# A change to a kernel

A Trainium2 kernel in raw Bass. Each change is traced through the code before it is run; then its result is given, and at the end why.

## The inputs

The reference program's inputs, by name, type and shape:

~~~text
x: float32 [2, 512, 128]
cond_1024: float32 [2, 128]
L0_cond_weight: float32 [128, 128]
L0_attn_w_qkv: float32 [384, 128]
L0_attn_w_out: float32 [128, 128]
L0_cond2_W_router: float32 [8, 256]
L0_cond2_router_bias: float32 [8]
L0_cond2_s_w1: float32 [2, 256, 128]
L0_cond2_s_w3: float32 [2, 256, 128]
L0_cond2_s_w2: float32 [2, 128, 256]
L0_cond2_r_w1: float32 [8, 128, 128]
L0_cond2_r_w2: float32 [8, 128, 128]
L0_ffn_W1: float32 [128, 32]
L0_ffn_b1: float32 [32]
L0_ffn_W2: float32 [32, 8]
L0_ffn_b2: float32 [8]
L0_ffn_Wa: float32 [8, 128, 512]
L0_ffn_Wb: float32 [8, 512, 128]
~~~

## The kernel

This version passes the check below. Parts that the changes do not touch are left out, as marked.

~~~python
import numpy as np
from contextlib import ExitStack
import concourse.bass as bass
from concourse import mybir
ALU = mybir.AluOpType
ACT = mybir.ActivationFunctionType
AX = mybir.AxisListType
F32 = mybir.dt.float32
F32R = mybir.dt.float32r
BF16 = mybir.dt.bfloat16
U32 = mybir.dt.uint32
P = 128
B, S, D = 2, 512, 128
NT = B * S
H, HD = 16, 8
HG = 4
NG = H // HG
GROUPS = B * NG
KB = S // P
VC = 2 * HD
PARTS = 3
TOP = HG * PARTS * HD
ROWS = TOP + 2 * HG
# ... lines 24 to 26 left out
BANK = 512
EXPERTS, SHARED, HID_S, HID_R = 8, 2, 256, 128
ZONES, TOPZ, DFF, RH = 8, 3, 512, 32
SPREAD_UNITS = [[(j, qb, i * 2 * P) for i, qb in enumerate(blocks)] for blocks in ((0, 1), (2,), (3,)) for j in range(HG)]
PAIRED_UNITS = [[(2 * h2 + i, 1, i * 2 * P) for i in range(2)] for h2 in range(2)]
PAIRED_UNITS += [[(j, qb, 0)] for qb in (2, 3) for j in range(HG)] + [[(j, 0, j * P) for j in range(HG)]]
MX_UNITS = [SPREAD_UNITS if n < 2 else PAIRED_UNITS for n in range(GROUPS)]
MX_LIST = [(n, u) for n in range(GROUPS) for u in range(len(MX_UNITS[n]))]
# ... lines 35 to 38 left out
FFN_UNITS = TOPZ * ZM
E_TOTAL = B * EXP_UNITS
UNITS = [u for b in range(B) for u in
# ... lines 42 to 48 stand in the diff
SLICES = 11
ST_ORDER = [("project", 0), ("project", 1)]
for _n in range(GROUPS):
    ST_ORDER += [("exp", _n, _u) for _u in range(STU)]
def units_to(n, u=0):
    return sum(len(x) for x in MX_UNITS[:n]) + u
# ... lines 55 to 62 stand in the diff
for _n in range(GROUPS):
    RING_ORDER += [("max", *_u) for _i in range(SLICES) for _u in max_units(_n, _i)]
RING_ORDER += [("out", 0), ("route", 0)]
AT = {
# ... lines 67 to 77 left out
    "exp 1": [10],
# ... lines 79 to 82 left out
    "turn sums": [2],
    "spread sums": [6],
    "project 1": [8],
    "route 1": [11],
    "zone hidden": [17, 29],
# ... lines 88 to 97 stand in the diff
ZSLOTS = 4
UP_COLS = SHARED * 2 * HID_S + EXPERTS * HID_R
DN_COLS = (SH_UNITS + EXPERTS) * D
C_ID, C_HEAD, C_MASK, C_END = 0, 128, 128 + HG, 256 + HG
S2 = S // 2
# ... lines 103 to 107 left out
def f32_of(ap):
    return ap.bitcast(F32)
def due(name, i):
    return [k for k, at_ in enumerate(AT[name]) if at_ == i]
def program(nc, io, scratch, out):
    ctx = ExitStack()
    with ctx:
        def sb(name, shape, dt=F32):
            return ctx.enter_context(nc.sbuf_tensor("t_" + name, shape, dt))
        def sem(name):
            return ctx.enter_context(nc.semaphore(name))
        psum = ctx.enter_context(nc.psum_tensor("psum", [P, 8, BANK], F32))
        ST, PV, QM = psum[:, 2:6, :], psum[:, 6, :], psum[:, 7, :]
        OUT, MISC = psum[:, 7, :], psum[:, 6, :]
# ... lines 122 to 127 left out
        xT = sb("xT", [P, NT])
# ... lines 129 to 136 left out
        stacked = sb("stacked", [P, 2 * GROUPS, S], F32R)
        v_all = sb("v_all", [P, (GROUPS * KB * HG + 1) * VC])
# ... lines 139 to 141 left out
        max_pad = [sb(f"max_pad{s}", [P, KB, P], BF16) for s in range(2)]
# ... lines 143 to 153 left out
        k_pad = [k_two[0][:], k_two[1][:], stacked[:, 8:12, :]]
# ... lines 155 to 160 left out
        w_mod = p1[:, 0, 0:B * D].rearrange("p (b o) -> p b o", b=B)
        turns = raw[:, 0:2 * S].rearrange("p (h t c) -> p h t c", h=2, t=2)
# ... lines 163 to 165 left out
        at = 2 * S + 6 * D
        xc = raw[:, at:at + B * S].rearrange("p (b t) -> p b t", b=B)
        rope_c, rope_s = [raw[:, at + B * S:at + B * S + S], o_sb[1][:]], [packed_sum[:], packed_out[:]]
        rope_t = [[t.rearrange("p (t c) -> p t c", t=2) for t in (c, s)] for c, s in zip(rope_c, rope_s)]
        roped = x1[:].rearrange("p (i t) -> p i t", i=2)
        qk_hi = dn_hi[:, 0:2 * S].rearrange("p (i t) -> p i t", i=2)
        qk_lo = dn_lo[:, 0:2 * S].rearrange("p (i t) -> p i t", i=2)
# ... lines 173 to 175 left out
        unrot = flat[1][:, 8:12, :]
# ... lines 177 to 206 left out
        euler = sb("euler", [P, KB, EXPERTS])
# ... lines 208 to 217 left out
        ones_row = sb("ones_row", [1, P])
# ... lines 219 to 221 left out
        def sum_of(i):
            return MISC if UNITS[i][:2] == ("zone", 1) else OUT
        zw_all = sb("zw_all", [P, B, TOPZ])
# ... lines 225 to 231 stand in the diff
            logits expneg gate_step gate_ready gateT_full gateT_copied
            up_full act_done silu_done h_ready hi_done lo_done down_done x2_ready x2_hi_ready x2_lo_ready
            x12_ready z_hid z_tanh z_logit z_step z_diff z_exp z_w z_bc z_all a_hi b_hi a_lo b_lo y_ready stored_y
            euler_ready gates_out""".split()
# ... lines 236 to 242 stand in the diff
         logits, expneg, gate_step, gate_ready, gateT_full, gateT_copied,
         up_full, act_done, silu_done, h_ready, hi_done, lo_done, down_done, x2_ready, x2_hi_ready, x2_lo_ready,
         x12_ready, z_hid, z_tanh, z_logit, z_step, z_diff, z_exp, z_w, z_bc, z_all, a_hi, b_hi, a_lo, b_lo, y_ready,
         stored_y, euler_ready, gates_out) = (sems[n] for n in names)
# ... lines 247 to 250 left out
        spilled = [sem(f"spilled_{x}") for x in "qk"]
        ld_stack = {n: [sem(f"ld_stack{x}{n}") for x in "qk"] for n in range(BY_PE, GROUPS)}
        stored = [sem(f"stored{s}") for s in range(2)]
        ld_gate = [sem(f"ld_gate{e}") for e in range(EXPERTS)]
        xc_ready = [sem(f"xc_ready{k}") for k in range(3)]
        ld_raw = [sem(f"ld_raw{k}") for k in range(len(SPLITS))]
        block = ctx.enter_context(nc.Block())
        def cols(b):
            return slice(b * S, (b + 1) * S)
# ... lines 260 to 268 left out
        def pair_of(i):
            r = i % RING
            return psum[:, 2 * r:2 * r + 2, :]
        def first_cond(h):
            return psum[:, 1 if h else 6, 0:S2]
# ... lines 274 to 280 stand in the diff
            if i in LO_POOL:
                return hidden[i % RING]
            return pair_of(i)[:, 1, :]
        laid_all = scratch[GROUPS + 1:].rearrange("n p t -> (n p) t")
        def laid_row(n, i):
            return (i * (GROUPS - BY_PE) + n - BY_PE) * TOP
        ones_dram = laid_all[laid_row(GROUPS, 1):laid_row(GROUPS, 1) + 2 * HG * HG, :]
        def laid(n, i):
            return laid_all[laid_row(n, i):laid_row(n, i) + TOP, :]
        def laid_parts(first, last, i):
            at = laid_row(first, i)
            return laid_all[at:at + (last - first) * TOP, :].rearrange("(x r) t -> x r t", r=PARTS)
        def spill(queue, first, last, i, done):
            b = first // NG
            q = slice(32 * (first - b * NG), 32 * (last - b * NG))
            parts = laid_parts(first, last, i)
            hi, lo = ((slice(0, 2), 2), (slice(0, 3, 2), 1))[i]
            queue.wait_ge(hi_ready, 4 * b + (i + 1 if b else 3 + i))
            queue.dma_start(parts[:, hi, :], f32_of(qk_hi[q, i, :]).unsqueeze(1).broadcast_to(
                [32 * (last - first), 2, S])).then_inc(done[i], 16)
            queue.wait_ge(lo_ready, 4 * b + (i + 1 if b else 3 + i))
            queue.dma_start(parts[:, lo, :], f32_of(qk_lo[q, i, :])).then_inc(done[i], 16)
        def head_rows(j):
            return slice(j * PARTS * HD, (j + 1) * PARTS * HD)
        def slot_of(*item):
            return 2 * (ST_ORDER.index(item) % 2)
# ... lines 307 to 311 left out
        def _(sp):
            sp.dma_start(cond[:], io["condT"]).then_inc(ld_cond, 16)
            sp.dma_start(xT[:, 0:S2], io["xT"][:, 0:S2]).then_inc(ld_xa, 16)
            sp.dma_start(xT[:, S2:S], io["xT"][:, S2:S]).then_inc(ld_xb, 16)
            sp.dma_start(turns[:, 0, :, :], io["rotary"][:, 0:S].rearrange("p (t c) -> p t c", t=2)).then_inc(ld_rota, 16)
            sp.dma_start(pattern, io["pattern"]).then_inc(ld_sel, 16)
            sp.dma_start(turns[:, 1, :, :], io["rotary"][:, S:2 * S].rearrange("p (t c) -> p t c", t=2)).then_inc(ld_rotb, 16)
            sp.dma_start(xT[:, cols(1)], io["xT"][:, cols(1)]).then_inc(ld_x1, 16)
            sp.dma_start(consts, io["consts"][:, 0:C_MASK]).then_inc(ld_const, 16)
            sp.dma_start(head_mask[:], io["head"]).then_inc(ld_head, 16)
            sp.wait_ge(causal_zero, 1)
# ... lines 323 to 330 left out
            def pad_k(n, pairs=(0, 1)):
# ... lines 332 to 334 left out
                for h2 in pairs:
                    if n < BY_PE:
                        sp.wait_ge(rep_copied, 3)
                    for j in (2 * h2, 2 * h2 + 1):
                        q = head_rows(j)
                        src = f32_of(stacked[q, n, 0:3 * P]) if n < BY_PE else laid(n, 1)[q, 0:3 * P]
                        sp.dma_start(f32_of(k_pad[s][q, j, 0:3 * P]), src).then_inc(k_padded[s][h2], 16)
# ... lines 342 to 344 left out
            def load_k(n):
                sp.dma_start(f32_of(stacked[0:TOP, n, :]), laid(n, 1)).then_inc(ld_stack[n][1], 16)
            def load_q(n):
                if n >= BUFS:
                    sp.wait_ge(st_full, (n - 2) * STU)
                sp.dma_start(f32_of(q_mov[n % BUFS][0:TOP, :]), laid(n, 0)).then_inc(ld_stack[n][0], 16)
# ... lines 351 to 353 left out
            def load_experts(k):
                c = slice(k * S, (k + 1) * S)
                if k == 0:
                    sp.wait_ge(v_ready, B)
                    sp.wait_ge(roped_ready, 6)
# ... lines 359 to 384 left out
            sp.dma_start(ones_dram, io["ones"]).then_inc(ones_out, 16)
            sp.wait_ge(ones_out, 16)
# ... lines 387 to 390 left out
            sp.wait_ge(spilled_1[0], 16 * SPILLS)
            sp.wait_ge(q1_zero, 1)
            pad_q(1)
            sp.wait_ge(spilled_1[1], 16 * SPILLS)
            load_k(1)
            sp.wait_ge(pads_zero, 1)
# ... lines 397 to 399 left out
            sp.wait_ge(spilled[1], 16 * SPILLS)
            load_k(2)
            sp.wait_ge(spilled[0], 16 * SPILLS)
            pad_q(2)
            sp.wait_ge(pads_zero, 2)
            pad_k(1)
            sp.wait_ge(k2_zero, 1)
# ... lines 407 to 409 left out
            for n in range(GROUPS):
                if n == 1:
                    for written in spilled:
                        sp.wait_ge(written, 2 * 16 * SPILLS)
# ... lines 414 to 454 left out
            for b in range(B):
                sp.wait_ge(y_ready, b + 1)
                sp.dma_start(out[:, cols(b)], y[:, b, :]).then_inc(stored_y, 16)
            sp.wait_ge(stored_y, 16 * B)
        @block.gpsimd
        def _(pool):
            G = nc.gpsimd
            G.memset(warm[:], 0.0).then_inc(pads_early, 1)
            G.memset(f32_of(sel[:, 0, :, :]), 0.0).then_inc(sel_zero, 1)
            G.memset(dexp[:], -0.5).then_inc(exp_set, 1)
            G.memset(causal[:, 0:S - P], 0.0).then_inc(causal_zero, 1)
            pool.wait_ge(ld_cond, 32)
            G.tensor_tensor(w_cond_sq, w_cond, w_cond, ALU.mult).then_inc(sq_ready, 1)
            pool.wait_ge(exp_set, 1)
            pool.wait_ge(dvar_ready, 1)
# ... lines 470 to 485 stand in the diff
                if k == UP_COLS // S:
                    for written in spilled:
# ... lines 488 to 499 stand in the diff
            def place_max(n):
                s = n % 2
# ... lines 502 to 504 left out
                else:
                    pool.wait_ge(pads_early, n + 2)
                G.tensor_copy(max_rows[s][:, :, :, 0], row_max[s][:]).then_inc(mhi_ready, 1)
                pool.wait_ge(mhi_ready, n + 1)
                G.tensor_tensor(max_rows[s][:, :, :, 1], row_max[s][:], max_rows[s][:, :, :, 0],
                                ALU.subtract).then_inc(m_ready, 1)
            def spread_last_queries(n):
                pool.wait_ge(qm_copied, n + 1)
                if n == 0:
                    pool.wait_ge(ld_head, 16)
                    pool.wait_ge(rep_copied, 4)
                else:
                    pool.wait_ge(st_full, STU * n)
                    pool.wait_ge(ld_stack[n][0], 16)
# ... lines 519 to 528 stand in the diff
                    if c == 1 and n + 1 < GROUPS:
                        place_max(n + 1)
                    for o in ((0,) if c < 2 else (0, 2 * P)):
                        tri = probs[n % 2][:, c, :, o:o + P]
# ... lines 533 to 549 stand in the diff
                if i == EXP_UNITS:
                    pool.wait_ge(x1_hi_ready, B)
                    G.tensor_tensor(x1_lo[:, 1, :], x1[:, cols(1)], f32_of(x1_hi[:, 1, :]),
                                    ALU.subtract).then_inc(x1_lo_ready, 1)
# ... lines 554 to 558 left out
                G.tensor_tensor(h_lo[i % SLOTS], hidden[i % RING], f32_of(h_hi[i % SLOTS]),
                                ALU.subtract).then_inc(lo_done, 1)
            for b in range(B):
                pool.wait_ge(x1_ready, b + 1)
                pool.wait_ge(x2_ready, b + 1)
                G.tensor_tensor(x12[:, b, :], x1[:, cols(b)], x2[:, b, :], ALU.add).then_inc(x12_ready, 1)
                pool.wait_ge(z_diff, b + 1)
                if b == 0:
                    pool.wait_ge(euler_ready, 1)
                G.tensor_tensor(zexp[:, b, :], euler[0:1, 0, 0:TOPZ], zdiff[:, b, :], ALU.pow).then_inc(z_exp, 1)
                for k in range(TOPZ):
                    z = b * TOPZ + k
                    w = zone_w[z % ZSLOTS]
                    zone = G.value_load(zidx[0:1, b, k:k + 1], min_val=0, max_val=ZONES - 1)
                    pool.wait_ge(a_hi, z + 1)
                    G.tensor_tensor(w[:, 1, :], zone_a[:, bass.ds(zone, 1), :], f32_of(w[:, 0, :]),
                                    ALU.subtract).then_inc(a_lo, 1)
                    G.tensor_copy(w[:, 2, :], zone_b[:, bass.ds(zone, 1), :]).then_inc(b_hi, 1)
                    pool.wait_ge(b_hi, z + 1)
                    G.tensor_tensor(w[:, 3, :], zone_b[:, bass.ds(zone, 1), :], f32_of(w[:, 2, :]),
                                    ALU.subtract).then_inc(b_lo, 1)
        @block.vector
        def _(dve):
            V = nc.vector
            V.memset(f32_of(q_pad[1][0:TOP]), 0.0).then_inc(q1_zero, 1)
            dve.wait_ge(ld_cond, 32)
            V.tensor_scalar(ys[:], cond[:], float(np.float32(1.0) / np.sqrt(np.float32(D))), None,
                            ALU.mult).then_inc(ys_ready, 1)
            dve.wait_ge(ys_ready, 1)
            V.tensor_tensor(ys_sq[:], ys[:], ys[:], ALU.mult).then_inc(ys_ready, 1)
            for b in range(B):
# ... lines 590 to 596 stand in the diff
            def half(h):
                return slice(h * S2, (h + 1) * S2)
            def rotate(i, h):
                dve.wait_ge(qk_ready, 2 * h + i + 1)
                V.tensor_tensor(rope_t[i][h], first_turn(i, h), turns[:, h, :, :],
                                ALU.mult).then_inc(rope_ready, 1)
            def add_turned(i, h):
                dve.wait_ge(rope_ready, 2 * h + i + 1)
                V.tensor_tensor(roped[:, i, half(h)], rope_t[i][h][:, 0, :], rope_t[i][h][:, 1, :],
                                ALU.add).then_inc(roped_ready, 1)
# ... lines 607 to 612 stand in the diff
                if u == 0 and n >= 2:
                    dve.wait_ge(m_ready, n - 1)
                dve.wait_ge(mx_full, units_to(n, u + 1))
                for j, qb, o in MX_UNITS[n][u]:
# ... lines 617 to 622 left out
            def place_first_max():
                s, n = 0, 0
                dve.wait_ge(mx_reduced, units_to(1))
                dve.wait_ge(pads_early, 2)
                V.tensor_copy(max_rows[s][:, :, :, 0], row_max[s][:]).then_inc(mhi_ready, 1)
                dve.wait_ge(mhi_ready, n + 1)
                V.tensor_tensor(max_rows[s][:, :, :, 1], row_max[s][:], max_rows[s][:, :, :, 0],
                                ALU.subtract).then_inc(m_ready, 1)
# ... lines 631 to 634 left out
            def normalise(b):
                rows = EARLY if b else P
                dve.wait_ge(packed, 32 * (b + 1))
                V.tensor_tensor(packed_out[0:rows, :], packed_out[0:rows, :], packed_sum[0:rows, :],
                                ALU.mult).then_inc(onorm_ready, 1)
# ... lines 640 to 645 left out
            def normalise_last():
                dve.wait_ge(spread_full, 1)
                V.tensor_tensor(o_sb[1][:], o_sb[1][:], MISC, ALU.mult).then_inc(last_norm, 1)
            def residual(b):
                dve.wait_ge(proj_ready, b + 1)
                bank = ring("out", 0) if b == 0 else MISC
                V.tensor_tensor(x1[:, cols(b)], bank, xT[:, cols(b)], ALU.add).then_inc(x1_ready, 1)
# ... lines 653 to 656 left out
            def x1_high(b):
                dve.wait_ge(x1_ready, b + 1)
                V.tensor_copy(x1_hi[:, b, :], x1[:, cols(b)]).then_inc(x1_hi_ready, 1)
            def x1_low(b):
                dve.wait_ge(x1_hi_ready, b + 1)
                V.tensor_tensor(x1_lo[:, b, :], x1[:, cols(b)], f32_of(x1_hi[:, b, :]),
                                ALU.subtract).then_inc(x1_lo_ready, 1)
# ... lines 664 to 710 left out
            def choose_zones(b):
# ... lines 712 to 715 left out
                V.tensor_scalar(zdiff[:, b, :], ztop[:, b, 0:TOPZ], ztop[:, b, 0:1], None,
                                ALU.subtract).then_inc(z_diff, 1)
            def weigh_zones(b):
# ... lines 719 to 721 left out
                V.tensor_scalar(zw[:, b, :], zexp[:, b, :], zinv[:, b:b + 1], None, ALU.mult).then_inc(z_w, 1)
# ... lines 723 to 726 left out
            def finish_hidden(i):
# ... lines 728 to 736 left out
                if kind == "shared":
                    if i:
                        dve.wait_ge(h_ready, i)
                    V.scalar_tensor_tensor(silu, act_out[r], 1.0, pair[:, 0, :], ALU.add,
                                           ALU.mult).then_inc(silu_done, 1)
                    n_silu[0] += 1
                    dve.wait_ge(silu_done, n_silu[0])
                    V.tensor_tensor(hidden_of(i), silu, pair[:, 1, :], ALU.mult).then_inc(h_ready, 1)
                else:
                    dve.wait_ge(ld_gate[w], 16 * (b + 1))
                    V.tensor_tensor(hidden_of(i), hidden_of(i), gate_of[w],
                                    ALU.mult).then_inc(h_ready, 1)
            def hidden_lo(i):
# ... lines 750 to 757 left out
                if UNITS[i][0] == "zone":
                    V.scalar_tensor_tensor(h_lo[i % SLOTS], hidden_of(i), weight_of(i), f32_of(h_hi[i % SLOTS]), ALU.mult,
                                           ALU.subtract).then_inc(lo_done, 1)
                else:
                    V.tensor_tensor(h_lo[i % SLOTS], hidden_of(i), f32_of(h_hi[i % SLOTS]), ALU.subtract).then_inc(lo_done, 1)
            def x2_low(b):
                dve.wait_ge(x2_hi_ready, b + 1)
                V.tensor_tensor(x2_lo[:, b, :], x2[:, b, :], f32_of(x2_hi[:, b, :]),
                                ALU.subtract).then_inc(x2_lo_ready, 1)
# ... lines 767 to 779 left out
                add_turned(i, 1)
            dve.wait_ge(ld_const, 32)
            for n, u in MX_LIST:
# ... lines 783 to 788 stand in the diff
                    normalise(0)
            dve.wait_ge(ld_small, 16)
# ... lines 791 to 830 left out
        def _(act):
# ... lines 832 to 836 left out
            act.wait_ge(q1_zero, 1)
            A.copy(k_pad[2][0:TOP], f32_of(q_pad[1][0:TOP])).then_inc(k2_zero, 1)
            def take_sel():
                q = slice(0, 32)
                act.wait_ge(sel_zero, 1)
                act.wait_ge(ld_sel, 16)
                A.copy(sel[q, 0, :, :], pattern.rearrange("p (t m) -> p t m", t=4)).then_inc(sel_ready, 1)
            def half(h):
                return slice(h * S2, (h + 1) * S2)
            def take_hi_half(i, h):
                act.wait_ge(roped_ready, 2 * h + i + 1)
                A.copy(qk_hi[:, i, half(h)], roped[:, i, half(h)]).then_inc(hi_ready, 1)
            def take_hi(i):
                act.wait_ge(roped_ready, 4 + i + 1)
                act.wait_ge(rep_ready, 2 * BY_PE + 2)
                for written in spilled:
                    act.wait_ge(written, 16 * SPILLS)
                A.copy(qk_hi[:, i, :], roped[:, i, :]).then_inc(hi_ready, 1)
            def place_q0(j, h):
                act.wait_ge(rep_ready, 2 * h + 1)
                if (j, h) == (0, 0):
                    act.wait_ge(ld_const, 32)
                A.activation(q_pad[0][0:TOP, j, half(h)], first_stack(0, h)[0:TOP, :], ACT.Identity,
                             scale=consts[0:TOP, C_HEAD + j:C_HEAD + j + 1]).then_inc(q0_placed, 1)
            def copy_k0(h):
                act.wait_ge(rep_ready, 2 * h + 2)
                A.copy(stacked[0:TOP, 0, half(h)], first_stack(1, h)[0:TOP, :]).then_inc(rep_copied, 1)
            def copy_q0(h):
                act.wait_ge(rep_ready, 2 * h + 1)
                A.copy(q_mov[0][0:TOP, half(h)], first_stack(0, h)[0:TOP, :]).then_inc(rep_copied, 1)
            def modulated(b, o, bank):
                act.wait_ge(cond_ready, 2 + b)
                act.wait_ge(dinv_ready, 1)
                A.activation(o, bank, ACT.Identity, scale=dinv[:, b:b + 1]).then_inc(xc_ready[1 + b], 1)
            def copy_v(b):
                act.wait_ge(v_ready, b + 1)
                if b == 0:
                    act.wait_ge(v_ones, 1)
                v_cols = v_all[:, 0:GROUPS * KB * HG * VC].rearrange("p (n k j c) -> p n k j c", n=GROUPS, k=KB, j=HG)
                for kb in range(KB):
                    A.copy(v_cols[:, b * NG:(b + 1) * NG, kb, :, 0:HD],
                           PV[:, kb * P:(kb + 1) * P].rearrange("p (g j d) -> p g j d", g=NG, j=HG)
                           ).then_inc(v_copied, 1)
            def copy_projection(i):
                act.wait_ge(qk_ready, 4 + 2 * i + 2)
                at_ = slot_of("project", i)
                A.copy(unrot[:, 2 * i:2 * i + 2, :], ST[:, at_:at_ + 2, :]).then_inc(pj_copied, 1)
            def exp(n, u):
                s = n % 2
                c, h2 = divmod(u, 2)
                act.wait_ge(st_full, STU * n + u + 1)
                if n >= 2 and u == 0:
                    act.wait_ge(pv_full, n - 1)
                if n == 1 and u == 4:
                    act.wait_ge(roped_ready, 6)
                at_ = slot_of("exp", n, u)
                if c < 2:
                    w = S - c * P
                    o, scores = probs[s][:, c, 2 * h2:2 * h2 + 2, 0:w], ST[:, at_:at_ + 2, 0:w]
                elif h2 == 0:
                    o = probs[s][:, 2, :, 0:2 * P]
                    scores = ST[:, at_:at_ + 2, :].rearrange("p b (j q) -> p (b j) q", j=2)
                else:
                    o = probs[s][:, 2, :, 2 * P:3 * P]
                    scores = ST[:, at_, :].rearrange("p (j q) -> p j q", j=HG)
                A.activation(o, scores, ACT.Exp, scale=float(1.0 / np.sqrt(np.float32(HD)))).then_inc(exp_done, 1)
            def copy_qm(n):
                act.wait_ge(qm_full, n + 1)
                A.copy(q_mov[n % BUFS][TOP:ROWS, :], qm_bank(n)[TOP:ROWS, :]).then_inc(qm_copied, 1)
# ... lines 906 to 910 left out
            def x1_high(b):
                act.wait_ge(x1_ready, b + 1)
                A.copy(x1_hi[:, b, :], x1[:, cols(b)]).then_inc(x1_hi_ready, 1)
# ... lines 914 to 947 left out
            def gates_t_copy(b):
                act.wait_ge(gateT_full, b + 1)
                act.wait_ge(stored[0], 16 * (GROUPS // 2))
                A.copy(gate_rows[b], psum[0:KB * EXPERTS, 7 - b, 0:P]).then_inc(gateT_copied, 1)
# ... lines 952 to 977 left out
            def split_high(k):
                hi, lo, c, at_ = chunks[k]
                act.wait_ge(ld_raw[k], 16)
                if k == UP_COLS // S:
                    for written in spilled:
                        act.wait_ge(written, 2 * 16 * SPILLS)
# ... lines 984 to 1000 left out
            modulated(1, xc[:, 1, :], psum[:, 2, :])
            copy_q0(1)
            spill(act, 2, NG, 1, spilled)
# ... lines 1004 to 1006 left out
            copy_projection(0)
            copy_qm(0)
# ... lines 1009 to 1028 stand in the diff
                    exp_of_minus_logits(0)
                exp(n, 5)
                if (n, 2) in SPLITS:
# ... lines 1032 to 1036 left out
            for i in range(1, N_UNITS):
# ... lines 1038 to 1051 left out
                for _ in due("exp 1", i):
# ... lines 1053 to 1058 left out
        def _(pe):
            T = nc.tensor
            pe.wait_ge(pads_early, 1)
            def keep_warm(times, bank=psum[:, 0, :]):
                for _ in range(times):
                    T.matmul(bank, warm[:, 0:P], warm[:], start=True, stop=True)
            keep_warm(WARM)
            pe.wait_ge(ys_ready, 2)
            pe.wait_ge(sq_ready, 1)
            T.matmul(QM[:, 0:B], w_cond_sq, ys_sq[:], start=True, stop=True).then_inc(dsum_ready, 1)
            def modulate_half(h):
                pe.wait_ge(mod_ready, 1)
# ... lines 1071 to 1081 stand in the diff
                    pe.wait_ge(q0_placed, 2 * HG)
                    pe.wait_ge(rep_copied, 4)
                    return
                kind, n, *u = ST_ORDER[k - 2]
                if kind == "exp":
                    pe.wait_ge(exp_done, STU * n + u[0] + 1)
                else:
                    pe.wait_ge(pj_copied, n + 1)
            def wait_ring(*item):
                k = RING_ORDER.index(item)
                if k < len(RING_BANKS):
                    if k == 1:
                        pe.wait_ge(xc_ready[1], 1)
                    elif k == 2:
                        pe.wait_ge(rep_copied, 1)
# ... lines 1097 to 1102 left out
            def project_half(i, h):
                pe.wait_ge(xc_ready[h], 1)
                pe.wait_ge(ld_wk if i else ld_wq, 16)
                for t in range(2):
                    last = T.matmul(first_turn(i, h)[:, t, :], w_qk[:, i, t, :],
                                    xc[:, 0, h * S2:(h + 1) * S2], start=True, stop=True)
                last.then_inc(qk_ready, 1)
            def project(i, t):
                if t == 0:
# ... lines 1112 to 1117 stand in the diff
                         start=True, stop=True).then_inc(qk_ready, 1)
# ... lines 1119 to 1126 stand in the diff
                pe.wait_ge(ld_wv, 16)
                for kb in blocks:
                    last = T.matmul(PV[:, kb * P:(kb + 1) * P], xc[:, b, kb * P:(kb + 1) * P],
                                    w_v, start=True, stop=True)
                if blocks[-1] == KB - 1:
                    last.then_inc(v_ready, 1)
            def stack_half(i, h):
# ... lines 1134 to 1140 stand in the diff
                bank = first_stack(i, h)
                half = slice(h * S2, (h + 1) * S2)
                T.matmul(bank, sel[:, 0, 2 * i, :], qk_hi[:, i, half], start=True, stop=False)
                T.matmul(bank, sel[:, 0, 2 * i + 1, :], qk_lo[:, i, half], start=False, stop=True).then_inc(rep_ready, 1)
            def scores_for_max(n, u):
                s = n % 2
                pieces = MX_UNITS[n][u]
                if n == 0:
                    if u < 2 * HG:
                        pe.wait_ge(q0_placed, u + 1)
                    if u in (0, HG):
                        pe.wait_ge(rep_copied, 3 if u else 1)
                elif u == 0:
                    pe.wait_ge(q_padded[s], 16 * HG * ((n + 1) // 2))
# ... lines 1155 to 1161 stand in the diff
                    for padded in k_padded[n % BUFS]:
                        pe.wait_ge(padded, 32 * (n // BUFS + 1))
                    last = T.matmul(bank.rearrange("p (j k) -> p j k", j=HG), q_mov[n % BUFS][0:TOP, 0:P],
                                    k_pad[n % BUFS][0:TOP, :, 0:P], start=True, stop=True)
                else:
                    for j, qb, o in pieces:
                        width = max(2 * P, P * (qb + 1))
                        last = T.matmul(bank[:, o:o + width], q_pad[s][0:TOP, j, qb * P:(qb + 1) * P],
                                        stacked[0:TOP, n, 0:width], start=True, stop=True)
                last.then_inc(mx_full, 1)
            def lay_max_under_q(n):
                pe.wait_ge(m_ready, n + 1)
                if n:
                    wait_slot("exp", n - 1, STU - 1)
# ... lines 1176 to 1179 left out
                for qb in range(KB):
                    last = T.matmul(qm_bank(n)[:, qb * P:(qb + 1) * P], max_pad[n % 2][:, qb, :], minus_ident_b[:],
                                    start=True, stop=True)
                last.then_inc(qm_full, 1)
            def scores_for_exp(n, u):
                s = n % BUFS
                c, h2 = divmod(u, 2)
                if u == 0:
                    pe.wait_ge(qm_copied, n + 1)
                    if n == 0:
                        pe.wait_ge(rep_copied, 4)
# ... lines 1191 to 1196 left out
                wait_slot("exp", n, u)
                at_ = slot_of("exp", n, u)
                q = q_mov[s][0:ROWS, :]
                if c < 2:
                    for i in range(2):
                        k = k_pad[s][0:ROWS, 2 * h2 + i, c * P:(c + 1) * P]
                        last = T.matmul(ST[:, at_ + i, 0:S - c * P], k, q[:, c * P:S], start=True, stop=True)
                elif h2 == 0:
                    for j in range(HG):
                        o = j % 2 * 2 * P
# ... lines 1207 to 1213 stand in the diff
                last.then_inc(st_full, 1)
            def weigh_v(n, kb, lo, hi):
                c = min(kb, 2)
                pe.wait_ge(masked, 3 * n + c + 1)
                if kb == 0 and lo == 0:
                    if n:
                        pe.wait_ge(pv_copied, n)
                    else:
                        pe.wait_ge(v_copied, KB * B)
                o = lo - kb * P + (2 * P if kb == 3 else 0)
                for j in range(HG):
                    v0 = ((n * KB + kb) * HG + j) * VC
                    last = T.matmul(PV[32 * j:32 * j + 32, lo:hi], v_all[:, v0:v0 + 32],
                                    probs[n % 2][:, c, j, o:o + hi - lo], start=(kb == 0 and lo == 0),
                                    stop=(kb == KB - 1), skip_group_check=True)
                if kb == KB - 1:
# ... lines 1230 to 1258 stand in the diff
                pe.wait_ge(onorm_ready, b + 1)
                pe.wait_ge(ld_small, 16)
                if b == 0:
                    wait_ring("out", 0)
                    T.matmul(ring("out", 0), small[:, W_OUT:W_OUT + D], packed_out[:],
                             start=True, stop=True).then_inc(proj_ready, 1)
                else:
                    pe.wait_ge(last_norm, 1)
                    T.matmul(MISC, small[0:EARLY, W_OUT:W_OUT + D], packed_out[0:EARLY, :], start=True, stop=False)
                    T.matmul(MISC, small[:, W_LAST:W_LAST + D], o_sb[1][:], start=False,
                             stop=True).then_inc(proj_ready, 1)
            def turn_sums():
                pe.wait_ge(pv_copied, GROUPS)
                for t in range(KB):
                    last = T.matmul(MISC[:, t * HG:(t + 1) * HG], o_sb[1][:, t * P:(t + 1) * P],
                                    small[:, W_SPREAD:W_SPREAD + HG], start=True, stop=True)
                last.then_inc(sums_turned, 1)
            def spread_sums():
                pe.wait_ge(last_inv, 1)
                for t in range(KB):
                    last = T.matmul(MISC[:, t * P:(t + 1) * P], inv_last[:, t, :, :].rearrange("p j r -> p (j r)"),
# ... lines 1280 to 1358 left out
            def transpose_gates(b):
# ... lines 1360 to 1363 left out
                last = T.transpose(psum[0:KB * EXPERTS, 7 - b, 0:P], gate[:, b].rearrange("p e t -> p (e t)"), f32_of(ident_r[:]))
                last.then_inc(gateT_full, 1)
            def zone_hidden(b):
# ... lines 1367 to 1371 left out
                T.matmul(MISC[0:RH, 64:65], small[:, W_Z1:W_Z1 + RH], pooled[:, b:b + 1],
                         start=True, stop=True).then_inc(z_hid, 1)
            def zone_logits(b):
                pe.wait_ge(z_tanh, b + 1)
                T.matmul(MISC[0:1, 72:80], hid[:, b:b + 1], small[0:RH, W_Z2:W_Z2 + ZONES],
                         start=True, stop=True).then_inc(z_logit, 1)
            def zone_spread(b):
                pe.wait_ge(z_w, b + 1)
                T.matmul(MISC[:, 80:80 + TOPZ], ones_row[:], zw[:, b, :], start=True, stop=True).then_inc(z_bc, 1)
            for n in range(GROUPS):
                def maximum(i):
                    for unit in max_units(n, i):
                        scores_for_max(*unit)
                scores_for_exp(n, 0)
# ... lines 1386 to 1393 stand in the diff
                    weigh_v(n - 1, 2, 2 * P, S)
                    weigh_v(n - 1, 3, 3 * P, S)
# ... lines 1396 to 1510 left out
~~~

## The check

Each version is built for the chip and then run in the instruction-level simulator with its race detector on. The run must end, and the outputs must be finite and agree with the reference within bounds. A version can fail by a data race, a semaphore race, a deadlock, NaN or inf, wrong values, a read of memory that it has not written, or a refusal by the build. The simulator fills memory that was never written with NaN and refuses most reads of bytes that still belong to an earlier tile.

## Change 1, to the kernel above

~~~diff
--- before.py
+++ after.py
@@ -42,7 +42,7 @@
          [("shared", b, i) for i in range(SH_UNITS)] + [("routed", b, e) for e in range(EXPERTS)]] + \
         [("zone", b, i) for b in range(B) for i in range(FFN_UNITS)]
 N_UNITS = len(UNITS)
-LEADS = (0, 4, 4, 5, 6, 7, 7, 7)
+LEADS = (0, 4, 5, 5, 5, 5, 5, 5)
 FIRST = LEADS[1]
 BY_PE = 1
 SPILLS = 2
@@ -55,8 +55,8 @@
 def max_units(n, i):
     rest = MX_LIST[units_to(n + 1, LEADS[n + 1]):units_to(n + 2)] if n + 1 < GROUPS else []
     lead = MX_LIST[units_to(n + 2):units_to(n + 2, LEADS[n + 2])] if n + 2 < GROUPS else []
-    mine, i, k = (rest, i, (len(rest) + 5) // 2) if i < (len(rest) + 5) // 2 else \
-                 (lead, i - (len(rest) + 5) // 2, SLICES - (len(rest) + 5) // 2)
+    k = min(len(rest), 6)
+    mine, i, k = (rest, i, k) if i < k else (lead, i - k, SLICES - k)
     return mine[len(mine) * i // k:len(mine) * (i + 1) // k]
 RING_ORDER = [("max", 0, _u) for _u in range(len(MX_UNITS[0]))]
 RING_ORDER += [("max", 1, _u) for _u in range(2)] + [("lay", 0)] + [("max", 1, _u) for _u in range(2, FIRST)]
@@ -88,10 +88,12 @@
     "zone logits": [19, 32],
     "zone spread": [24, 35],
 }
+LATE_LOWS = [(2, 3), (2, 8)]
 INV_AT = [(6, 8), (7, 10)]
 SPLITS = {(3, 0): 0, (3, 2): 1, (4, 0): 2, (4, 2): 3, (5, 0): 4, (5, 2): 5, (6, 0): 6}
 EXPERT_LOADS = [(), (0, 1), (2, 3), (4, 5), (6,), (), (), ()]
-WARM = 8
+BESIDE = {6: (0, 0), 8: (0, 1), 10: (1, 0)}
+WARM = 5
 RING, SLOTS = 3, 4
 LO_POOL = [*range(0, 4), *range(12, 16)]
 LAG = 4
@@ -225,7 +227,7 @@
         names = """
             ld_cond ld_xa ld_xb ld_x1 ld_wq ld_wk ld_wv ld_rota ld_rotb ld_sel ld_const ld_head ld_small ld_zones
             pads_early ys_ready sq_ready dsum_ready dinv_ready mod_ready exp_set dvar_ready cond_ready
-            qk_ready v_ready v_copied rope_ready roped_ready hi_ready lo_ready sel_zero sel_ready causal_zero q1_zero k2_zero pads_zero ones_out q_last_ready q0_placed pj_copied v_ones
+            qk_ready v_ready v_copied rope_ready roped_ready hi_ready lo_ready sel_zero sel_ready causal_zero q1_zero last_ones k2_zero pads_zero ones_out q_last_ready q0_placed pj_copied v_ones
             const_ready rep_ready rep_copied mx_full mx_reduced mhi_ready m_ready qm_full qm_copied st_full
             exp_done masked pv_full pv_copied packed
             temb_ready w_hi w_lo ld_sums inv_ready inv_stored onorm_ready sums_turned few_ready spread_full last_inv last_norm proj_ready x1_ready x1_hi_ready x1_lo_ready
@@ -236,7 +238,7 @@
         sems = {n: sem(n) for n in names}
         (ld_cond, ld_xa, ld_xb, ld_x1, ld_wq, ld_wk, ld_wv, ld_rota, ld_rotb, ld_sel, ld_const, ld_head, ld_small, ld_zones,
          pads_early, ys_ready, sq_ready, dsum_ready, dinv_ready, mod_ready, exp_set, dvar_ready, cond_ready,
-         qk_ready, v_ready, v_copied, rope_ready, roped_ready, hi_ready, lo_ready, sel_zero, sel_ready, causal_zero, q1_zero, k2_zero, pads_zero, ones_out, q_last_ready, q0_placed, pj_copied,
+         qk_ready, v_ready, v_copied, rope_ready, roped_ready, hi_ready, lo_ready, sel_zero, sel_ready, causal_zero, q1_zero, last_ones, k2_zero, pads_zero, ones_out, q_last_ready, q0_placed, pj_copied,
          v_ones, const_ready, rep_ready, rep_copied, mx_full, mx_reduced, mhi_ready, m_ready, qm_full, qm_copied,
          st_full, exp_done, masked, pv_full, pv_copied, packed,
          temb_ready, w_hi, w_lo, ld_sums, inv_ready, inv_stored, onorm_ready, sums_turned, few_ready, spread_full, last_inv, last_norm, proj_ready, x1_ready, x1_hi_ready, x1_lo_ready,
@@ -274,7 +276,7 @@
         def first_turn(i, h):
             return psum[:, 2 + 2 * h + i, :].rearrange("p (t c) -> p t c", t=2)
         def first_stack(i, h):
-            return psum[:, ((6, 7), (4, 5))[h][i], 0:S2]
+            return psum[:, ((3, 7), (4, 5))[h][i], 0:S2]
         def silus_before(i):
             return sum(u[0] == "shared" for u in UNITS[:i])
         def hidden_of(i):
@@ -470,16 +472,19 @@
             G.tensor_tensor(dinv[:], dvar[:], dexp[:], ALU.pow).then_inc(dinv_ready, 1)
             G.memset(f32_of(k_pad[0][0:TOP]), 0.0).then_inc(pads_zero, 1)
             G.memset(max_pad[0][:], 0.0).then_inc(pads_early, 1)
+            pool.wait_ge(pads_early, 2)
+            G.memset(f32_of(stacked[TOP:ROWS, 0:GROUPS, 3 * P:S]), 1.0).then_inc(last_ones, 1)
+            G.memset(f32_of(k_pad[1][0:TOP]), 0.0).then_inc(pads_zero, 1)
+            pool.wait_ge(last_ones, 1)
+            G.memset(max_pad[1][:], 0.0).then_inc(pads_early, 1)
+            G.memset(v_all[:], 1.0).then_inc(v_ones, 1)
+            G.memset(ones_row[:], 1.0)
+            G.memset(euler[:], float(np.e)).then_inc(euler_ready, 1)
             pool.wait_ge(lo_ready, 2)
             for i in range(2):
                 pool.wait_ge(hi_ready, 3 + i)
                 G.tensor_tensor(qk_lo[:, i, S2:S], roped[:, i, S2:S], f32_of(qk_hi[:, i, S2:S]),
                                 ALU.subtract).then_inc(lo_ready, 1)
-            G.memset(v_all[:], 1.0).then_inc(v_ones, 1)
-            G.memset(f32_of(k_pad[1][0:TOP]), 0.0).then_inc(pads_zero, 1)
-            G.memset(max_pad[1][:], 0.0).then_inc(pads_early, 1)
-            G.memset(ones_row[:], 1.0)
-            G.memset(euler[:], float(np.e)).then_inc(euler_ready, 1)
             def split_low(k):
                 hi, lo, c, at_ = chunks[k]
                 pool.wait_ge(w_hi, k + 1)
@@ -488,12 +493,12 @@
                         pool.wait_ge(written, 2 * 16 * SPILLS)
                 G.tensor_tensor(lo[:, c:c + S], raw[:, at_:at_ + S], f32_of(hi[:, c:c + S]),
                                 ALU.subtract).then_inc(w_lo, 1)
-            def turn(i):
+            def turn(i, t):
                 pool.wait_ge(pj_copied, i + 1)
-                for t, o in enumerate((rope_c[i], rope_s[i])):
-                    G.tensor_tensor(o.rearrange("p (h c) -> p h c", h=2),
-                                    unrot[:, 2 * i + t, :].rearrange("p (h c) -> p h c", h=2),
-                                    turns[:, :, t, :], ALU.mult).then_inc(rope_ready, 1)
+                o = (rope_c[i], rope_s[i])[t]
+                G.tensor_tensor(o.rearrange("p (h c) -> p h c", h=2),
+                                unrot[:, 2 * i + t, :].rearrange("p (h c) -> p h c", h=2),
+                                turns[:, :, t, :], ALU.mult).then_inc(rope_ready, 1)
             def turned(i):
                 pool.wait_ge(rope_ready, 4 + 2 * i + 2)
                 G.tensor_tensor(roped[:, i, :], rope_c[i], rope_s[i], ALU.add).then_inc(roped_ready, 1)
@@ -519,10 +524,11 @@
                 G.tensor_tensor(q_last[0:ROWS], f32_of(q_mov[n % BUFS][0:ROWS, 3 * P:S]).unsqueeze(1).broadcast_to([ROWS, HG, P]),
                                 head_mask[0:ROWS].unsqueeze(2).broadcast_to([ROWS, HG, P]),
                                 ALU.mult).then_inc(q_last_ready, 1)
-            turn(0)
+            pool.wait_ge(m_ready, 1)
+            turn(0, 0)
+            turn(0, 1)
             turned(0)
             spread_last_queries(0)
-            turn(1)
             for n in range(GROUPS):
                 for c in range(3):
                     pool.wait_ge(exp_done, STU * n + 2 * c + 2)
@@ -533,17 +539,12 @@
                         last = G.affine_select(out=tri, in_=tri, compare_op=ALU.is_ge, fill=0.0, base=0,
                                                pattern=[[0, HG], [1, P]], channel_multiplier=-1)
                     last.then_inc(masked, 1)
+                    if n == 0 and c < 2:
+                        turn(1, c)
+                    if n == 0 and c == 2:
+                        turned(1)
                     if c == 2 and n + 1 < GROUPS:
                         spread_last_queries(n + 1)
-                    if n == 0 and c == 0:
-                        turned(1)
-                    if n == 0 and c:
-                        pool.wait_ge(hi_ready, 4 + c)
-                        pool.wait_ge(rep_ready, 2 * BY_PE + 2)
-                        for written in spilled:
-                            pool.wait_ge(written, 16 * SPILLS)
-                        G.tensor_tensor(qk_lo[:, c - 1, :], roped[:, c - 1, :], f32_of(qk_hi[:, c - 1, :]),
-                                        ALU.subtract).then_inc(lo_ready, 1)
                     if c and (n, 2 * c - 2) in SPLITS:
                         split_low(SPLITS[n, 2 * c - 2])
             for i in LO_POOL:
@@ -590,7 +591,6 @@
                 V.tensor_scalar(w_mod[:, b, :], w_cond, ys[:, b:b + 1], None, ALU.mult).then_inc(mod_ready, 1)
             dve.wait_ge(dsum_ready, 1)
             V.tensor_scalar(dvar[:], QM[:, 0:B], 1e-8, None, ALU.add).then_inc(dvar_ready, 1)
-            V.memset(f32_of(stacked[TOP:ROWS, 0:GROUPS, 3 * P:S]), 1.0).then_inc(q1_zero, 1)
             dve.wait_ge(dinv_ready, 1)
             dve.wait_ge(cond_ready, 1)
             V.tensor_scalar(xc[:, 0, 0:S2], first_cond(0), dinv[:, 0:1], None, ALU.mult).then_inc(xc_ready[0], 1)
@@ -607,6 +607,13 @@
             def take_low(i):
                 dve.wait_ge(hi_ready, i + 1)
                 V.tensor_tensor(qk_lo[:, i, half(0)], roped[:, i, half(0)], f32_of(qk_hi[:, i, half(0)]),
+                                ALU.subtract).then_inc(lo_ready, 1)
+            def take_late_low(i):
+                dve.wait_ge(hi_ready, 4 + i + 1)
+                dve.wait_ge(rep_ready, 2 * BY_PE + 2)
+                for written in spilled:
+                    dve.wait_ge(written, 16 * SPILLS)
+                V.tensor_tensor(qk_lo[:, i, :], roped[:, i, :], f32_of(qk_hi[:, i, :]),
                                 ALU.subtract).then_inc(lo_ready, 1)
             def reduce_max(n, u):
                 s = n % 2
@@ -783,6 +790,8 @@
                 reduce_max(n, u)
                 if (n, u + 1) == (0, len(MX_UNITS[0])):
                     place_first_max()
+                if (n, u) in LATE_LOWS:
+                    take_late_low(LATE_LOWS.index((n, u)))
                 if (n, u) == INV_AT[0]:
                     invert(0)
                 if (n, u) == INV_AT[1]:
@@ -1009,20 +1018,20 @@
             copy_projection(1)
             for n in range(GROUPS):
                 exp(n, 0)
-                if n == 1:
-                    take_hi(1)
                 exp(n, 1)
                 if 0 < n < GROUPS - 1:
                     copy_pv(n - 1)
+                if n == 1:
+                    take_hi(1)
                 exp(n, 2)
                 if n == 0:
                     copy_v(1)
                 if (n, 0) in SPLITS:
                     split_high(SPLITS[n, 0])
                 exp(n, 3)
-                exp(n, 4)
                 if n == 0:
                     take_hi(0)
+                exp(n, 4)
                 if n + 1 < GROUPS:
                     copy_qm(n + 1)
                 if n == GROUPS - 1:
@@ -1071,11 +1080,14 @@
                 pe.wait_ge(ld_xb if h else ld_xa, 16)
                 T.matmul(first_cond(h), w_mod[:, 0, :], xT[:, h * S2:(h + 1) * S2],
                          start=True, stop=True).then_inc(cond_ready, 1)
-            def modulate():
+            def modulate(h):
                 pe.wait_ge(mod_ready, 2)
                 pe.wait_ge(ld_x1, 16)
                 pe.wait_ge(rope_ready, 1)
-                T.matmul(psum[:, 2, :], w_mod[:, 1, :], xT[:, cols(1)], start=True, stop=True).then_inc(cond_ready, 1)
+                c = slice(h * S2, (h + 1) * S2)
+                last = T.matmul(psum[:, 2, c], w_mod[:, 1, :], xT[:, cols(1)][:, c], start=True, stop=True)
+                if h:
+                    last.then_inc(cond_ready, 1)
             def wait_slot(*item):
                 k = ST_ORDER.index(item)
                 if k < 2:
@@ -1112,6 +1124,8 @@
                     pe.wait_ge(xc_ready[2], 1)
                     if i == 0:
                         pe.wait_ge(rope_ready, 2)
+                        pe.wait_ge(q0_placed, HG)
+                        pe.wait_ge(rep_copied, 2)
                     else:
                         wait_slot("project", i)
                 T.matmul(ST[:, slot_of("project", i) + t, :], w_qk[:, i, t, :], xc[:, 1, :],
@@ -1119,8 +1133,6 @@
             def project_v(b, blocks=range(KB)):
                 if b == 0:
                     pe.wait_ge(xc_ready[0], 1)
-                    pe.wait_ge(q0_placed, HG)
-                    pe.wait_ge(rep_copied, 2)
                 else:
                     pe.wait_ge(v_copied, KB)
                 pe.wait_ge(xc_ready[1 + b], 1)
@@ -1134,7 +1146,7 @@
                 pe.wait_ge(sel_ready, 1)
                 pe.wait_ge(lo_ready, 2 * h + i + 1)
                 if h == 0:
-                    pe.wait_ge(xc_ready[0], 1)
+                    pe.wait_ge(rope_ready, 2)
                     pe.wait_ge(dinv_ready, 1)
                 else:
                     pe.wait_ge(rope_ready, 3 + i)
@@ -1155,7 +1167,7 @@
                     pe.wait_ge(ld_stack[n][1], 16)
                 wait_ring("max", n, u)
                 bank = ring("max", n, u)
-                if n == 0 and u in (1, 2, 3):
+                if n == 0 and u == 1:
                     keep_warm(1, bank)
                 if len(pieces) == HG:
                     pe.wait_ge(ld_stack[n][0], 16)
@@ -1207,7 +1219,7 @@
                         last = T.matmul(ST[:, at_ + j // 2, o:o + 2 * P], k_pad[s][0:ROWS, j, 2 * P:3 * P], q[:, 2 * P:S],
                                         start=True, stop=True)
                 else:
-                    pe.wait_ge(q1_zero, 2)
+                    pe.wait_ge(last_ones, 1)
                     pe.wait_ge(q_last_ready, n + 1)
                     last = T.matmul(ST[:, at_, :].rearrange("p (j q) -> p j q", j=HG), stacked[0:ROWS, n, 3 * P:S],
                                     q_last[0:ROWS], start=True, stop=True)
@@ -1230,29 +1242,31 @@
                     last.then_inc(pv_full, 1)
             modulate_half(0)
             modulate_half(1)
+            keep_warm(1)
             for h in range(2):
                 project_half(0, h)
                 project_half(1, h)
             stack_half(0, 0)
+            modulate(0)
             stack_half(1, 0)
-            modulate()
-            for u in range(HG):
+            modulate(1)
+            scores_for_max(0, 0)
+            project_v(0, (0, 1))
+            scores_for_max(0, 1)
+            project_v(0, (2, 3))
+            scores_for_max(0, 2)
+            stack_half(0, 1)
+            scores_for_max(0, 3)
+            stack_half(1, 1)
+            for u in range(HG, len(MX_UNITS[0])):
                 scores_for_max(0, u)
-            stack_half(0, 1)
-            stack_half(1, 1)
-            scores_for_max(0, 4)
-            project_v(0, (0, 1))
-            scores_for_max(0, 5)
-            project_v(0, (2, 3))
-            for u in range(6, len(MX_UNITS[0])):
-                scores_for_max(0, u)
-                if u in (8, 10):
-                    project(0, u // 2 - 4)
+                if u in BESIDE:
+                    project(*BESIDE[u])
             scores_for_max(1, 0)
             scores_for_max(1, 1)
-            project(1, 0)
+            project(1, 1)
             lay_max_under_q(0)
-            project(1, 1)
+            project_v(1)
             for u in range(2, FIRST):
                 scores_for_max(1, u)
             def project_out(b):
@@ -1386,8 +1400,6 @@
                 maximum(0)
                 scores_for_exp(n, 1)
                 maximum(1)
-                if n == 0:
-                    project_v(1)
                 maximum(2)
                 if n:
                     weigh_v(n - 1, 1, P, S)
~~~

### Trace

1. Hunks in order.
- LEADS becomes (0,4,5,5,5,5,5,5); `max_units` uses k = min(len(rest), 6).
- LATE_LOWS and BESIDE are new; WARM goes 8 to 5.
- `last_ones` is added to the names and to the unpacking, at the same place.
- `first_stack(0,0)` moves from bank 6 to bank 3.
- Pool: the memsets of the stacked ones rows, k_pad[1], max_pad[1], v_all, ones_row and euler now precede the qk_lo halves. `turn` is split by t, `turned(1)` moves, and the batch-1 qk_lo work leaves Pool.
- DVE: the ones memset goes and `take_late_low` comes.
- ACT: `take_hi(0)` moves before exp(0,4), and `take_hi(1)` after exp(1,1) and copy_pv(0).
- PE: `modulate` is halved, the start-up is reordered, and waits move from `project_v` to `project`.

2. `max_units`, run by hand. MX_UNITS lengths are 12, 12, then 11 each.
- n=0: rest is (1,4..11), 8 units over slices 0 to 5; lead is (2,0..4) over slices 6 to 10.
- n=1: rest is (2,5..10), one per slice 0 to 5; lead is (3,0..4).
- n=6: rest is (7,5..10), and lead is empty because n+2 is not below 8.
- n=7: rest is empty and k=0, so `i < k` is false and the divisor is SLICES-0=11.

No zero division occurs, every unit comes once, and RING_ORDER is built from the same function.

3. Bank 3. Does the new first_stack(0,0) overwrite first_turn(1,0), which is 2+0+1=3? `stack_half` at h=0 now waits `rope_ready, 2`, which follows rotate(1,0)'s read. The removed xc_ready[0] wait protected first_cond(0) in bank 6. Bank 6 is next written by `project_v(0)`, which still waits xc_ready[0]. Bank 7 keeps dinv_ready for the QM read. The readers of bank 3 are place_q0(j,0) and copy_q0(0); its next writer is project(0,1), behind `q0_placed, HG` and `rep_copied, 2` taken in project(0,0). The order of the ACT copies is left out, but scores_for_max needs copy_k0(0) at count 1 and copy_k0(1) at 3, which puts copy_q0(0) at 2.

4. `modulate` halves. Both write bank 2, after `rope_ready, 1` frees first_turn(0,0). Only h=1 increments, so cond_ready goes 1, 2, 3 and modulated(1) waits 3. The Trainium skill's tensor-engine page says matmuls complete in program order, so the last increment covers both. Project(0,0) rewrites bank 2 after xc_ready[2]. The added `keep_warm(1)` writes bank 0, which the first max unit takes later on PE itself.

5. PE start-up, for deadlock. scores(0,0) needs q0_placed 1 and rep_copied 1, fed by stacks (0,0) and (1,0), both already issued. Units 0 to 3 read columns 0:256 only, so the h=1 stacks may come after unit 2. stack_half(0,1) needs lo_ready 3 from Pool, whose preceding memsets wait only on Pool's own semaphores. Unit 4 needs q0_placed 5 and rep_copied 3, both after stack_half(1,1). BESIDE gives project(0,0), (0,1), (1,0) at u=6, 8, 10, then (1,1) follows: each t once. project(1,0) passes wait_slot with q0_placed 8 and rep_copied 4, which frees banks 4 and 5. project_v(1) comes after lay(0) and waits v_copied 4; v_ready 1 was raised long before. ACT's copy_v(0) call is left out, but nothing printed makes it depend on project_v(1).

6. Pool memsets. The rows TOP:ROWS (96 to 103) of stacked slots 0 to 7 are disjoint from load_k and copy_k0 (rows 0:96) and from k_pad[2] (slots 8:12). The readers moved from `q1_zero, 2` to `last_ones, 1`; the printed remaining q1_zero waits need 1. pads_early reaches 2 and is waited before the later group; max_pad[1] gives 3, the value place_max(1) needs. pads_zero still goes 1, 2. v_ones precedes copy_v(0). The declaration of k_two is left out, so nothing can be said of an alias.

7. Turns. Do Pool's rope_ready increments 5 and 6 mix with DVE's 3 and 4? Project(0,0) alone proves only 2, but `pool.wait_ge(m_ready, 1)` places Pool after place_first_max, issued after all DVE rotations with their waits. It also covers overwriting rope buffers and roped: take_low is earlier on DVE, ACT's four hi halves were awaited by Pool, and Pool's own low halves were awaited by stack_half before mx_full. turn(1,0) gives 7, turn(1,1) 8, and turned waits 8.

8. turned(1) now comes after masked 3, so pv_full 1 no longer implies it. Who overwrites its inputs? unrot appears to sit in the c=2 part of the second probabilities buffer; exp(1,4) waits `roped_ready, 6`. load_experts(0) waits roped_ready 6 before touching raw. o_sb[1] is first written by copy_pv(1), in the n=2 pass, after exp(1,4). The packing DMA is left out, but SP waits for spilled 64 at n=1, which needs lo_ready 6 and so turned(1).

9. take_late_low against the spills. It writes qk_lo[:, i, :] after rep_ready 4 and spilled 32 on both. Group 1 uses spilled_1, which is not waited here. After reduce (2,3), all group 1 max units have completed; their first one waited q_padded[1] and ld_stack[1][1], both issued after spilled_1[0] and [1]. That orders it. For take_hi(0), exp(0,3) follows scores_for_max(1,0) on PE, which gives the same chain. lo_ready 5 and 6 cannot mix with 3 and 4, since rep_ready 4 required lo_ready 4.

10. Deadlock of the late lows. DVE stops after (2,3) (n=0, slice 9) for hi_ready 5, which needs exp(0,3), roped_ready 5 and spilled. The placement of scores_for_exp(0,3) is left out; six units over eleven slices put it earlier. DVE stops after (2,8) (n=1, slice 3) for hi_ready 6: exp(1,1), copy_pv(0), roped_ready 6. scores_for_exp(1,1) precedes maximum(1), and the weigh_v calls of n-1 are printed just after maximum(2). They need masked 3, raised before turned(1). place_max(1) needs only group 1's reductions, before (2,3). place_max(2) comes after (2,8), while Pool has already done turned(1). No cycle appears. SP's batch-1 spill waits longer for lo_ready 6; its call is left out, but group 2's load_k and pad_q, and pad_k(1), are printed before the SP loop, so (2,8) and exp(1,1) do not need it.

11. Same-engine and operand checks. take_late_low uses fp32 subtraction in SBUF with all operands from partition 0, legal on VectorE. The GpSimd memset touches SBUF only. INV_AT's (6,8) and (7,10) exist in 11-unit groups. (6,8) moves from slice 1 to slice 3 of n=5, still before its consumers.

12. Weighing. No fault follows from the printed lines. The riskiest access is take_late_low's overwrite of qk_lo while group 1's spill could still read it; `pe.wait_ge(q_padded[s], ...)` with `ld_stack[n][1]`, carried through mx_full, closes it. The remaining doubt lies in left-out SP and ACT lines, mainly a hang around lo_ready 6. The forecast is that the version passes.

Verdict before the run: it passes the check (chance of passing: 80 in 100).

### Result

The version passed the check. It also gave the right result on a Trainium2 chip.

## Why change 1 passed

A near version failed with a data race:

~~~text
RaceCondition: Serialization hazard (Pool instruction with Q7 core 6 writing SBUF partitions 96-111 then Pool instruction with Q7 core 0 writing SBUF partitions 96-111): the earlier instruction is Pool instruction #13 and engine Pool is only synchronized with Pool instructions through #10 when the current instruction issues; two Q7 cores both reading, or both writing, the same 16 SBUF partitions at the same time can corrupt data and hang the Pool engine (seen on trn2 hardware). Make the Pool engine wait for the earlier instruction's completion before it issues the current one.
Earlier instruction:
[cut]
~~~

From that version to this one (the hunks that bear on the fault; 3 others are left out):

~~~diff
--- before.py
+++ after.py
@@ -473,6 +473,8 @@
             G.memset(f32_of(k_pad[0][0:TOP]), 0.0).then_inc(pads_zero, 1)
             G.memset(max_pad[0][:], 0.0).then_inc(pads_early, 1)
-            G.memset(f32_of(stacked[TOP:ROWS, 0:GROUPS, 3 * P:S]), 1.0).then_inc(q1_zero, 1)
+            pool.wait_ge(pads_early, 2)
+            G.memset(f32_of(stacked[TOP:ROWS, 0:GROUPS, 3 * P:S]), 1.0).then_inc(last_ones, 1)
             G.memset(f32_of(k_pad[1][0:TOP]), 0.0).then_inc(pads_zero, 1)
+            pool.wait_ge(last_ones, 1)
             G.memset(max_pad[1][:], 0.0).then_inc(pads_early, 1)
             G.memset(v_all[:], 1.0).then_inc(v_ones, 1)
~~~

The easiest place to break is the ones memset that this change moves from VectorE to Pool: `G.memset(f32_of(stacked[TOP:ROWS, 0:GROUPS, 3 * P:S]), 1.0)`. TOP is 96 and ROWS is 104. By the message, Q7 cores are counted from the operand's start partition, so core 0 writes partitions 96-111. The memset `G.memset(max_pad[0][:], 0.0)` just before it starts at 0 and spans 128 partitions, so its core 6 owns 96-111.

The near version had no wait between them and failed with "Q7 core 6 ... then ... Q7 core 0 writing SBUF partitions 96-111". The instructions are not named. The earlier is likely max_pad[0], the nearest earlier Pool write that reaches 96-111: `k_pad[0][0:TOP]` ends at partition 95, on core 5. The dinv write comes before both, and a wait for max_pad[0]'s completion covers it too.

`pool.wait_ge(pads_early, 2)` closes this: warm gives 1, max_pad[0] gives 2. The mirror case, core 0 of the ones memset then core 6 of max_pad[1], is closed by `pool.wait_ge(last_ones, 1)`. The k_pad[1] memset between them needs no wait for this, as it stays on 0-95. The deciding rule is in the message. The Trainium skill's GPSIMD page adds that consecutive Pool instructions are no barrier between cores. That the mirror pair would fail without its wait: not run.

The trace in hindsight. The forecast was right, but the trace missed the main hazard. Step 6 was the place: it saw `pads_early` "is waited before the later group" and never asked why, and it did not mention Pool's own wait on `last_ones`. Step 11 checked only that the memset "touches SBUF only", not its start at partition 96.

Step 12 is false in "The riskiest access is take_late_low's overwrite of qk_lo": the near run failed on the memsets over partitions 96-111.

The other numbers recount correctly. Steps 3, 6, 8, 9 and 10 leaned on left-out lines: ACT copy order, k_two, the alias of unrot, copy_pv's target, spilled_1 and the place of scores_for_exp(0,3). The pass settles step 12's doubt about a hang around lo_ready 6 in this build.

To carry over. When an instruction that starts at a nonzero partition moves onto Pool, map its Q7 cores from that start and compare them with the Pool instructions before and after it. Where different cores write the same 16 partitions, look for a Pool wait on the earlier one's completion.
